# A change to a kernel

A Trainium2 kernel in raw Bass. Each change is traced through the code before it is run; then its result is given, and at the end why.

## The inputs

The reference program's inputs, by name, type and shape:

~~~text
L0_attn_hidden_states: float32 [16, 256, 128]
L0_attn_Wq: float32 [128, 128]
L0_attn_bq: float32 [128]
L0_attn_Wk: float32 [128, 128]
L0_attn_bk: float32 [128]
L0_attn_Wv: float32 [128, 128]
L0_attn_bv: float32 [128]
L0_attn_W1: float32 [128, 128]
L0_attn_b1: float32 [128]
L0_attn_W2: float32 [128, 16]
L0_attn_b2: float32 [16]
L0_ffn_router_w: float32 [32, 128]
L0_ffn_router_bias: float32 [32]
L0_ffn_gate_w: float32 [32, 128, 128]
L0_ffn_up_w: float32 [32, 128, 128]
L0_ffn_down_w: float32 [32, 128, 128]
L0_ffn_sgate_w: float32 [512, 128]
L0_ffn_sup_w: float32 [512, 128]
L0_ffn_sdown_w: float32 [128, 512]
L1_attn_ln1_g: float32 [128]
L1_attn_ln1_b: float32 [128]
L1_attn_ln2_g: float32 [128]
L1_attn_ln2_b: float32 [128]
L1_attn_time_decay: float32 [128]
L1_attn_time_first: float32 [128]
L1_attn_time_mix_k: float32 [128]
L1_attn_time_mix_v: float32 [128]
L1_attn_time_mix_r: float32 [128]
L1_attn_att_Wk: float32 [128, 128]
L1_attn_att_Wv: float32 [128, 128]
L1_attn_att_Wr: float32 [128, 128]
L1_attn_att_Wo: float32 [128, 128]
L1_attn_cm_k: float32 [128]
L1_attn_cm_r: float32 [128]
L1_attn_ffn_Wk: float32 [512, 128]
L1_attn_ffn_Wr: float32 [128, 128]
L1_attn_ffn_Wv: float32 [128, 512]
L1_ffn_shared_w1: float32 [512, 128]
L1_ffn_shared_w2: float32 [128, 512]
L1_ffn_experts_w1: float32 [8, 512, 128]
L1_ffn_experts_w2: float32 [8, 128, 512]
L1_ffn_gate_w: float32 [8, 128]
~~~

## The kernel

This version passes the check below. Parts that the changes do not touch are left out, as marked.

~~~python
import itertools
from contextlib import ExitStack
import numpy as np
import concourse.bass as bass
from concourse import mybir
F32 = mybir.dt.float32
F32R = mybir.dt.float32r
BF16 = mybir.dt.bfloat16
I32 = mybir.dt.int32
ALU = mybir.AluOpType
ACT = mybir.ActivationFunctionType
AX = mybir.AxisListType
P = 128
NB, T = 16, 256
TILES = NB * T // P
GROUPS = 8
TPG = TILES // GROUPS
# ... lines 18 to 20 left out
N = TILES * P
# ... lines 22 to 44 left out
def pipelined(eng, n, step):
    assert n % 2 == 0
    step(0, 0)
    with eng.Fori(0, n // 2 - 1) as i2:
# ... lines 49 to 54 left out
def groups(eng, group):
    group(0, True)
    with eng.Fori(1, GROUPS) as g:
# ... lines 58 to 64 left out
class Chain:
    def __init__(self, eng, sem, base=0):
        self.eng, self.sem, self.base, self.n = eng, sem, base, 0
# ... lines 68 to 70 left out
    def wait(self):
        self.eng.wait_ge(self.sem, FROM + self.base + self.n)
# ... lines 73 to 75 left out
def build(nc, a, out):
    top = ExitStack()
    with top:
# ... lines 79 to 90 left out
        def plain_semaphore(name):
# ... lines 92 to 105 left out
        h_tok = keep("h_tok", N)
# ... lines 107 to 196 left out
        with ExitStack() as s:
            x_loaded = [semaphore("x_loaded") for _ in range(XPARTS)]
            made = semaphore("constants_made")
            with nc.Block() as block:
                @block.sync
                def _(sp):
                    per = NB // XPARTS
                    for i in range(XPARTS):
                        sp.dma_start(x_tok[:, i * per * T:(i + 1) * per * T].rearrange("p (b u c) -> p b u c", u=TPB, c=P),
# ... lines 206 to 226 left out
def attention0(nc, a, env):
    x_tok, y_tok, h_tok = env["x_tok"], env["y_tok"], env["h_tok"]
    ident, ones = env["ident"], env["ones"]
    phase = ExitStack()
    with phase:
# ... lines 232 to 243 left out
        with ExitStack() as s:
            def tb(name, cols, dt=F32, rows=P):
                return s.enter_context(nc.sbuf_tensor(name, [rows, cols], dt))
            sem = lambda n: env["semaphore"](n)
# ... lines 248 to 256 left out
            rows_fm = {"q": h_tok, "k": y_tok}
# ... lines 258 to 277 left out
            with nc.Block() as block:
                @block.sync
                def _(sp):
                    for n in w:
                        sp.dma_start(w[n][:, :], a[n]).then_inc(weights, 16)
                    for n in b:
                        sp.dma_start(b[n][:, :], a[n]).then_inc(weights, 16)
                    for i, n in enumerate("qk"):
                        sp.dma_start(w_qk[:, i * P:(i + 1) * P], a["W" + n]).then_inc(weights, 16)
                        sp.dma_start(b_qk[:, i * P:(i + 1) * P],
                                     a["b" + n].rearrange("c o -> o c").partition_broadcast(P)).then_inc(weights, 16)
                    sp.wait_ge(cleared, FROM + 4)
                    for r in range(2):
                        sp.dma_start(w2[:, r * HR:r * HR + HEADS], a["W2"]).then_inc(weights, 16)
                        sp.dma_start(b2[r * HR:r * HR + HEADS, :], a["b2"]).then_inc(weights, 16)
                    for rows, done in zip(env["sorted_rows"], env["rows_cleared"]):
                        for x in rows:
                            sp.dma_start(x.rearrange("(p n) c -> p n c", p=P),
# ... lines 296 to 305 left out
                def _(pe):
                    env["transposes"](pe, h_tok, ps[6:8], rows_ready, fm_ps, fm_sb, range(GPH))
                    pe.wait_ge(weights, FROM + WLOADS * 16)
                    hf = h_fm[:, :].rearrange("p (b t l) -> p l b t", t=HI, l=LO)
                    for half in range(2):
# ... lines 311 to 322 left out
                        if not half:
                            env["transposes"](pe, h_tok, ps[6:8], rows_ready, fm_ps, fm_sb, range(GPH, GROUPS))
# ... lines 325 to 395 left out
                def _(dve):
# ... lines 397 to 414 left out
                    def normed(g):
                        for t in range(g * TPG, (g + 1) * TPG):
                            last = nc.vector.tensor_scalar(h_tok[:, t * P:(t + 1) * P], x_tok[:, t * P:(t + 1) * P],
# ... lines 418 to 490 left out
            sem = lambda n: env["semaphore"](n)
# ... lines 492 to 745 left out
                        signs = quad >= QS // 2
                        if quad == 0:
                            pe.wait_ge(masks_dve, FROM + (b_ + 1) * (QS // 2))
                            pe.wait_ge(vals_ready, FROM + b_ + 1)
                            pe.wait_ge(sums_out, FROM + b_)
                        if quad == QS // 2:
                            pe.wait_ge(masks_act, FROM + (b_ + 1) * (QS // 2))
                            for ic in range(TPB):
                                for j in range(TPB):
                                    vo = (j * HEADS + HALF) * HV
                                    nc.tensor.matmul(pso[ic * 2 + 1][:, 0:HALF * HV], ones_bf[:, :],
                                                     vals[parity][:, vo:vo + HALF * HV], start=(j == 0), stop=False,
                                                     skip_group_check=True)
                        for h in range(HQ):
                            head = quad * HQ + h
                            o = (head % HALF) * HV
                            for ic in range(TPB):
                                for j in range(TPB):
                                    vo = (j * HEADS + head) * HV
                                    last = nc.tensor.matmul(
                                        pso[ic * 2 + head // HALF][:, o:o + HV],
                                        mask[parity][quad][j][:, h * T + ic * P:h * T + ic * P + P],
                                        vals[parity][:, vo:vo + HV], start=(j == 0 and not signs),
                                        stop=(j == TPB - 1), skip_group_check=True)
                        last.then_inc(masked, 1)
                    def step(b_, parity):
                        now, before = not is_at(b_, NB), not is_at(b_, 0)
                        if now:
                            spread_q(b_, 0)
                        if before:
                            mask_values(b_ - 1, 1 - parity, 0)
                            mask_values(b_ - 1, 1 - parity, 1)
                        if now:
                            spread_q(b_, 2)
                        if before:
                            mask_values(b_ - 1, 1 - parity, 2)
                            mask_values(b_ - 1, 1 - parity, 3)
                        if now:
                            spread_q(b_, 1)
                            spread_q(b_, 3)
                    pipelined(pe, NB, step)
WE0, WE1 = 3 * P, 2 * CH1 * P
BIG = float(2 ** 30)
def routed(nc, a, env, layer):
    x_tok, y_tok, h_tok, ident = (env[n] for n in ("x_tok", "y_tok", "h_tok", "ident"))
    stats, mean, rstd, spread = (env[n] for n in ("stats", "mean", "rstd", "spread"))
    gated = layer == 0
    E, K, SH, WE = ((E0, K0, SH0, WE0), (E1, K1, CH1, WE1))[layer]
    pre = f"e{layer}_"
    LW = E + 8
    NP, PT, GPP = 2, TILES // 2, GROUPS // 2
    PE_COLS = PT * E
    JT = -(-(K * PT + E - 1) // TPG) * TPG
    JQ = JT // TPG
    QUADS = NP * JQ
    ROWS = JT * P
    SU = GROUPS * SH
    XB, YB, GB, LAG = 4, 4, 4 if gated else 8, 6 if gated else 5
    TURN_AT = (9, 12, 15, 18)
    AT_TOTALS, AT_RANKS, AT_OWNERS = (17, 19, 22) if gated else (23, 26, 29)
    xs, cleared = env["sorted_rows"][layer], env["rows_cleared"][layer]
    assert ROWS == (ROWS0, ROWS1)[layer]
    ys = [nc.dram_tensor(f"{pre}ys{i}", (ROWS, P), F32, kind="Internal").ap() for i in range(1 if gated else NP)]
    if gated:
        assert ROWS == ROWS0
        ys.append(env["ys0"])
    OVER = NP - 1 if gated else NP
    with ExitStack() as s:
        def tb(name, cols, dt=F32, rows=P):
            return s.enter_context(nc.sbuf_tensor(pre + name, [rows, cols], dt))
        def bank(name, n=1):
            return s.enter_context(nc.psum_tensor(pre + "ps_" + name, [P, n * GW], F32))
        sem = lambda n: env["semaphore"](pre + n)
        plain = lambda n: env["plain_semaphore"](pre + n)
        SPLIT = (("sgate0", SH * P), ("sup0", SH * P)) if gated else (("sw1", SH * P),)
        w_hi = {n: tb(n + "_hi", c, F32R) for n, c in SPLIT}
        w_lo = {n: tb(n + "_lo", c, F32R) for n, c in SPLIT}
        w_down = tb("w_down", SH * P)
        w_all = tb("w_all", E * WE)
        router, bias = tb("router", E), tb("bias", E) if gated else None
        if gated:
            scale_y, shift_y, shift_x = tb("scale_y", TILES), tb("shift_y", TILES), tb("shift_x", TILES)
        else:
            scale_y, shift_y, shift_x = env["scale_y1"], env["shift_y1"], env["shift_x1"]
        ADDED, SCALED, NORMED = (0, 0, 0) if gated else (GPP, 2, 2)
        logits, left = tb("logits", PT * LW), tb("left", PT * LW)
        best, chosen, total = tb("best", PT * 8), tb("chosen", PT * 8), tb("total", PT)
        mask = tb("mask", PE_COLS, BF16)
        later, ones_bf = tb("later", P, BF16), tb("ones_bf", P, BF16)
        flow, one_row = tb("flow", PE_COLS), tb("one_row", E)
        count, padded, ends, base = (tb(n, E) for n in ("count", "padded", "ends", "base"))
        upto = tb("upto", PE_COLS)
        tile_start, below, owner = tb("tile_start", 1), tb("below", E), tb("owner", 1)
        gates, places = tb("gates", TILES * E), tb("places", TILES * E)
        place8 = tb("place8", TILES * 8)
        rows_of = env["rows_of0"] if gated else tb("rows_of", TILES * K, I32)
        tile_cols = tb("tile_cols", NP * JT, I32, rows=1)
        pick, weight = tb("pick", PE_COLS), env["weight0"] if gated else tb("weight", K * TILES)
        hidden, h_turned = ([tb(f"{n}{i}", GW) for i in range(2)] for n in ("hidden", "h_turned"))
        silu = [tb(f"silu{i}", GW) for i in range(2)] if gated else None
        x_rows = [tb(f"x_rows{i}", GW) for i in range(XB)]
        w_stage = x_rows[:len(SPLIT)]
        OWN = 4 if gated else GROUPS
        h_hi, h_lo = ([tb(f"{n}{i}", GW, F32R) for i in range(OWN)] for n in ("h_hi", "h_lo"))
        h_fm = [tb(f"h_fm{i}", GW) for i in range(OWN)]
        with ExitStack() as lent:
            def early(name, dt=F32):
                return [lent.enter_context(nc.sbuf_tensor(f"{pre}{name}{g}", [P, GW], dt)) for g in range(OWN, GROUPS)]
            h_hi, h_lo, h_fm = h_hi + early("h_hi", F32R), h_lo + early("h_lo", F32R), h_fm + early("h_fm")
        y_rows = [tb(f"y_rows{i}", GW) for i in range(YB)]
        got = [tb(f"got{i}", K * P) for i in range(GB)]
        x_turned = [tb(f"x_turned{i}", GW) for i in range(2)]
        L = logits[:, :].rearrange("p (t e) -> p t e", e=LW)
        R = left[:, :].rearrange("p (t e) -> p t e", e=LW)
        B = best[:, :].rearrange("p (t e) -> p t e", e=8)
        C = chosen[:, :].rearrange("p (t e) -> p t e", e=8)
        M = mask[:, :].rearrange("p (t e) -> p t e", e=E)
        G = gates[:, :].rearrange("p (t e) -> p t e", e=E)
        PL = places[:, :].rearrange("p (t e) -> p t e", e=E)
        P8 = place8[:, :].rearrange("p (t e) -> p t e", e=8)
        if gated:
            ps_gu = [bank(f"gu{i}", 2) for i in range(2)]
            ps_x = [bank(f"x{i}") for i in range(2)]
            ps_h, ps_y = bank("h"), bank("y")
            ps_t, ps_l, ps_count, ps_sum = ps_x[0], ps_x[1], ps_h, [ps_y]
        else:
            ps_up, ps_hh, ps_yy = ([bank(f"{n}{i}") for i in range(2)] for n in ("up", "h", "y"))
            ps_x, ps_l = [bank("x")], bank("l")
            ps_t, ps_count, ps_sum = ps_x[0], ps_hh[0], ps_yy
        small, big, staged = map(sem, ("small", "big", "staged"))
        hi_made, lo_made, constants = map(sem, ("hi_made", "lo_made", "constants"))
        y_scaled, y_normed, x_added, x_scaled = map(sem, ("y_scaled", "y_normed", "x_added", "x_scaled"))
        stats_own, root_own, hi_sb, table_read = map(sem, ("stats_own", "root_own", "hi_sb", "table_read"))
        h_ready, fm_ps, fm_sb, lo_sb, logit_ps, logit_sb = map(
            sem, ("h_ready", "fm_ps", "fm_sb", "lo_sb", "logit_ps", "logit_sb"))
        shifted, exped, mask_ready, counted, summed, ranked, placed, owner_ready, owner_ps = map(
            sem, ("shifted", "exped", "mask_ready", "counted", "summed", "ranked", "placed", "owner_ready", "owner_ps"))
        dve_own, gate_ps, up_ps, silu_ready, hidden_ready, sum_ps, sum_out = map(
            sem, ("dve_own", "gate_ps", "up_ps", "silu_ready", "hidden_ready", "sum_ps", "sum_out"))
        scattered = [plain(f"scattered{i}") for i in range(GROUPS)]
        loaded = [sem(f"loaded{i}") for i in range(XB)]
        stored = [sem(f"stored{i}") for i in range(YB)]
        gathered = [plain(f"gathered{i}") for i in range(GB)]
        x_ps, x_sb, first_ps, t_silu, t_hidden, h_ps, h_sb, y_ps, y_sb = map(
            sem, ("x_ps", "x_sb", "first_ps", "t_silu", "t_hidden", "h_ps", "h_sb", "y_ps", "y_sb"))
        combined, own = sem("combined"), sem("own")
        c_loaded = sem("c_loaded") if gated else None
        normed, x_ready = sem("normed"), sem("x_ready")
        x_stats_done = sem("x_stats_done") if gated else sem("out_stored")
        def tile(x, t):
            return x[:, t * P:(t + 1) * P]
        def group(x, g):
            return x[:, g * GW:(g + 1) * GW]
        with nc.Block() as block:
            @block.sync
            def _(sp):
                sp.dma_start(router[:, :], a["router" if gated else "gate_w1"]).then_inc(small, 16)
                if gated:
                    sp.dma_start(bias[:, :], a["router_bias"].partition_broadcast(P)).then_inc(small, 16)
                for i, (n, c) in enumerate(SPLIT):
                    sp.dma_start(w_stage[i][:, :], a[n]).then_inc(staged, 16)
                sp.dma_start(w_down[:, :], a["sdown0" if gated else "sw2"]).then_inc(big, 16)
                WC = E // 4 * WE
                for i in range(4):
                    sp.dma_start(w_all[:, i * WC:(i + 1) * WC],
                                 a["w0" if gated else "w1"][:, i * WC:(i + 1) * WC]).then_inc(big, 16)
                if gated:
                    for n in RWKV_IN:
                        sp.dma_start(env["c_in"][n][:, :], a[n]).then_inc(c_loaded, 16)
                sp.wait_ge(lo_made, FROM + len(SPLIT))
                for n in range(QUADS + LAG):
                    if n < QUADS:
                        part, q = divmod(n, JQ)
                        if q == 0:
                            for g in range(part * GPP, (part + 1) * GPP):
                                sp.wait_ge(scattered[g], 16 * TPG * K)
                        if n >= XB:
                            sp.wait_ge(x_ps, FROM + n - XB + 1)
                        sp.dma_start(x_rows[n % XB][:, :].rearrange("p (t c) -> p t c", c=P),
                                     xs[part][q * GW:(q + 1) * GW].rearrange("(t p) c -> p t c", p=P)).then_inc(
                                         loaded[n % XB], 16)
                    if n >= LAG:
                        m = n - LAG
                        sp.wait_ge(y_sb, FROM + m + 1)
                        sp.dma_start(ys[m // JQ][m % JQ * GW:(m % JQ + 1) * GW].rearrange("(t p) c -> p t c", p=P),
                                     y_rows[m % YB][:, :].rearrange("p (t c) -> p t c", c=P)).then_inc(stored[m % YB], 16)
                if not gated:
                    for g in range(GROUPS):
                        sp.wait_ge(x_ready, FROM + g + 1)
                        sp.dma_start(env["out"][g * BPG:(g + 1) * BPG].rearrange("b (u p) c -> p b u c", p=P),
                                     group(x_tok, g).rearrange("p (b u c) -> p b u c", u=TPB, c=P)).then_inc(
                                         x_stats_done, 16)
                    sp.wait_ge(x_stats_done, FROM + 16 * GROUPS)
                else:
                    for i in range(YB):
                        sp.wait_ge(stored[i], FROM + 16 * ((QUADS - 1 - i) // YB + 1))
                    sp.wait_ge(c_loaded, FROM + 16 * len(RWKV_IN))
            @block.gpsimd
            def _(pool):
                nc.gpsimd.memset(ones_bf[:, :], 1.0).then_inc(constants, 1)
                nc.gpsimd.memset(later[:, :], -1.0).then_inc(constants, 1)
                nc.gpsimd.memset(one_row[:, :], 1.0).then_inc(constants, 1)
                flow3 = flow[:, :].rearrange("p (e t) -> p e t", t=PT)
                nc.gpsimd.memset(flow3[:, :, 0:1], 0.0).then_inc(constants, 1)
                nc.gpsimd.memset(flow3[:, :, 1:PT], 1.0).then_inc(constants, 1)
                nc.gpsimd.iota(tile_start[:, 0:1], pattern=[[P * P, 1]], base=0, channel_multiplier=P,
                               allow_small_or_imprecise_dtypes=True).then_inc(constants, 1)
                pool.wait_ge(constants, FROM + 6)
                nc.gpsimd.affine_select(out=later[:, :], in_=later[:, :], compare_op=ALU.is_ge, fill=0.0, base=0,
                                        pattern=[[-1, P]], channel_multiplier=1).then_inc(constants, 1)
                for i, (n, c) in enumerate(SPLIT):
                    pool.wait_ge(staged, FROM + 16 * len(SPLIT))
                    nc.gpsimd.tensor_copy(w_hi[n][:, :], w_stage[i][:, :]).then_inc(hi_made, 1)
                    pool.wait_ge(hi_made, FROM + i + 1)
                    nc.gpsimd.tensor_tensor(w_lo[n][:, :], w_stage[i][:, :], w_hi[n][:, :].bitcast(F32),
                                            ALU.subtract).then_inc(lo_made, 1)
                if gated:
                    env["renew_semaphores"](pool)
                pool.wait_ge(cleared, 16 * NP)
                for part in range(NP):
                    pool.wait_ge(placed, FROM + part + 1)
                    for t in range(part * PT, (part + 1) * PT):
                        for k in range(K):
# ... lines 969 to 976 stand in the diff
                        pool.wait_ge(stored[i], FROM + 16 * ((last - 1 - i) // YB + 1))
                    for t in range(part * PT, (part + 1) * PT):
                        if t >= GB:
                            pool.wait_ge(combined, FROM + t - GB + 1)
                        for k in range(K):
                            nc.gpsimd.indirect_dma_start(
                                out=got[t % GB][:, k * P:(k + 1) * P], out_offset=None, in_=ys[part],
                                in_offset=bass.IndirectOffsetOnAxis(ap=rows_of[:, t * K + k:t * K + k + 1], axis=0),
                                bounds_check=ROWS - 1).then_inc(gathered[t % GB], 16)
            @block.tensor
            def _(pe):
                def turn(g):
                    if g >= NORMED:
                        pe.wait_ge(h_ready, FROM + g + 1 - NORMED)
                    pe.wait_ge(fm_sb, FROM + g)
                    for t in range(TPG):
                        last = nc.tensor.transpose(ps_t[:, t * P:(t + 1) * P], tile(h_tok, g * TPG + t), ident[:, :])
                    last.then_inc(fm_ps, 1)
                def route(g):
                    if g == 0:
                        pe.wait_ge(small, FROM + (32 if gated else 16))
                    pe.wait_ge(fm_sb, FROM + g + 1)
                    i = g % GPP
                    if i == 0 and g:
                        pe.wait_ge(owner_ps, FROM + g // GPP)
                        pe.wait_ge(table_read, FROM + g // GPP)
                    for t in range(TPG):
                        last = nc.tensor.matmul(ps_l[:, (i * TPG + t) * E:(i * TPG + t + 1) * E],
                                                h_fm[g][:, t * P:(t + 1) * P], router[:, :], start=True, stop=True)
                    last.then_inc(logit_ps, 1)
                def totals(part):
                    if part == 0:
                        pe.wait_ge(constants, FROM + 7)
                    pe.wait_ge(mask_ready, FROM + part + 1)
                    nc.tensor.matmul(ps_count[:, 0:PE_COLS], ones_bf[:, :], M.rearrange("p t e -> p e t"),
                                     start=True, stop=True).then_inc(counted, 1)
                def ranks(part):
                    pe.wait_ge(summed, FROM + part + 1)
                    nc.tensor.matmul(ps_count[:, 0:PE_COLS], later[:, :], mask[:, :], start=True, stop=True).then_inc(ranked, 1)
                def owners(part):
                    pe.wait_ge(owner_ready, FROM + part + 1)
                    nc.tensor.matmul(ps_l[0:1, 0:P], owner[:, :], ident[:, :], start=True, stop=True).then_inc(owner_ps, 1)
                def products(dst, name, o, g):
                    wh, wl = w_hi[name][:, o:o + P], w_lo[name][:, o:o + P]
                    nc.tensor.matmul(dst, wl, h_hi[g][:, :], start=True, stop=False)
                    nc.tensor.matmul(dst, wh, h_lo[g][:, :], start=False, stop=False)
                    return nc.tensor.matmul(dst, wh, h_hi[g][:, :], start=False, stop=True)
                def shared_first(n):
                    g, i = divmod(n, SH)
                    if n == 0:
                        pe.wait_ge(lo_made, FROM + len(SPLIT))
                    if i == 0:
                        pe.wait_ge(lo_sb, FROM + g + 1)
                    pe.wait_ge(hidden_ready, FROM + max(n - 1, 0))
# ... lines 1031 to 1095 left out
                def gate_up(n):
                    pe.reg_load(cols[n % 3], tile_cols[0:1, n * TPG:(n + 1) * TPG])
                    pe.wait_ge(x_sb, FROM + n + 1)
                    pe.wait_ge(t_hidden, FROM + max(n - 1, 0))
                    for t in range(TPG):
                        col = pe.snap(cols[n % 3][t], min_val=0, max_val=top)
                        last = nc.tensor.matmul(ps_gu[n % 2][:, t * 2 * P:(t + 1) * 2 * P],
                                                x_turned[n % 2][:, t * P:(t + 1) * P], at(w_all, col, 2 * P),
                                                start=True, stop=True)
                    last.then_inc(first_ps, 1)
                def turn_h(n):
                    pe.wait_ge(t_hidden, FROM + n + 1)
                    pe.wait_ge(h_sb, FROM + n)
                    for t in range(TPG):
                        o = slice(t * P, (t + 1) * P)
                        last = nc.tensor.transpose(ps_h[:, o], hidden[n % 2][:, o], ident[:, :])
                    last.then_inc(h_ps, 1)
                def down(n):
                    pe.wait_ge(h_sb, FROM + n + 1)
                    pe.wait_ge(y_sb, FROM + n)
                    for t in range(TPG):
                        o = slice(t * P, (t + 1) * P)
                        col = pe.snap(cols[n % 3][t], min_val=0, max_val=top)
                        last = nc.tensor.matmul(ps_y[:, o], h_turned[n % 2][:, o], at(w_all, col + 2 * P, P),
                                                start=True, stop=True)
                    last.then_inc(y_ps, 1)
                def up_wide(n):
                    q, t = divmod(n, TPG)
                    if t == 0:
                        pe.reg_load(cols[q % 2], tile_cols[0:1, n:n + TPG])
                        pe.wait_ge(x_sb, FROM + q + 1)
                    pe.wait_ge(t_hidden, FROM + max(n - 1, 0))
                    col = pe.snap(cols[q % 2][t], min_val=0, max_val=top)
                    nc.tensor.matmul(ps_up[n % 2][:, :], x_turned[q % 2][:, t * P:(t + 1) * P], at(w_all, col, CH1 * P),
                                     start=True, stop=True).then_inc(first_ps, 1)
                def turn_wide(n):
                    pe.wait_ge(t_hidden, FROM + n + 1)
                    pe.wait_ge(h_sb, FROM + max(n - 1, 0))
                    for i in range(CH1):
                        o = slice(i * P, (i + 1) * P)
                        last = nc.tensor.transpose(ps_hh[n % 2][:, o], hidden[n % 2][:, o], ident[:, :])
                    last.then_inc(h_ps, 1)
                def down_wide(n):
                    q, t = divmod(n, TPG)
                    pe.wait_ge(h_sb, FROM + n + 1)
                    if t == 0:
                        pe.wait_ge(y_sb, FROM + max(q - 1, 0))
                    for i in range(CH1):
                        col = pe.snap(cols[q % 2][t], min_val=0, max_val=top)
                        last = nc.tensor.matmul(ps_yy[q % 2][:, t * P:(t + 1) * P], h_turned[n % 2][:, i * P:(i + 1) * P],
                                                at(w_all, col + (CH1 + i) * P, P), start=(i == 0), stop=(i == CH1 - 1),
                                                skip_group_check=True)
                    last.then_inc(y_ps, 1)
                turn_x(0)
                if gated:
# ... lines 1151 to 1160 stand in the diff
                    for n in range(QUADS * TPG + 2):
                        if n < QUADS * TPG:
                            up_wide(n)
                        if 1 <= n <= QUADS * TPG:
                            turn_wide(n - 1)
                        if n % TPG == 1 and n // TPG + 1 < QUADS:
                            turn_x(n // TPG + 1)
                        if n >= 2:
                            down_wide(n - 2)
            def combine_slot(n):
                part, i = divmod(n, JQ if gated else JT)
                i -= 5 if gated else 10
                return (part - 1) * PT + i if part and 0 <= i < PT else None
            @block.scalar
            def _(act):
                def norm_y(g):
                    act.wait_ge(y_scaled, FROM + 1)
                    for t in range(g * TPG, (g + 1) * TPG):
                        last = nc.scalar.activation(tile(y_tok, t), tile(y_tok, t), ACT.Identity,
                                                    bias=shift_y[:, t:t + 1], scale=scale_y[:, t:t + 1])
                    last.then_inc(y_normed, 1)
                def norm_x(g):
                    if g // 2 >= SCALED:
                        act.wait_ge(x_scaled, FROM + g // 2 + 1 - SCALED)
                    for t in range(g * TPG, (g + 1) * TPG):
                        last = nc.scalar.activation(tile(h_tok, t), tile(x_tok, t), ACT.Identity,
                                                    bias=shift_x[:, t:t + 1], scale=rstd[:, t:t + 1])
                    last.then_inc(h_ready, 1)
                def turned(g):
                    act.wait_ge(fm_ps, FROM + g + 1)
                    nc.scalar.activation(h_fm[g][:, :], ps_t[:, :], ACT.Copy).then_inc(fm_sb, 1)
                def high(g):
                    act.wait_ge(fm_sb, FROM + g + 1)
                    nc.scalar.activation(h_hi[g][:, :], h_fm[g][:, :], ACT.Copy).then_inc(hi_sb, 1)
                def exps(part):
                    act.wait_ge(shifted, FROM + part + 1)
                    dst = G[:, part * PT:(part + 1) * PT]
                    nc.scalar.activation(dst, dst, ACT.Exp).then_inc(exped, 1)
                def shared(n):
                    if gated:
                        act.wait_ge(gate_ps, FROM + n + 1)
                        act.wait_ge(hidden_ready, FROM + max(n - 1, 0))
                        nc.scalar.activation(silu[n % 2][:, :], ps_gu[n % 2][:, 0:GW], ACT.Silu).then_inc(silu_ready, 1)
                    else:
                        act.wait_ge(up_ps, FROM + n + 1)
                        act.wait_ge(sum_ps, FROM + max(n - 1, 0))
                        nc.scalar.activation(hidden[n % 2][:, :], ps_up[n % 2][:, :], ACT.Silu).then_inc(hidden_ready, 1)
                if gated:
                    for g in range(GPP + 2):
                        norm_y(g)
                    norm_x(0)
                else:
                    norm_x(2)
                for g in range(GPP):
                    if g + 1 < GPP and g + 1 > NORMED:
# ... lines 1216 to 1221 left out
                    turned(GPP + 1)
                    for g in range(GPP + 2):
                        high(g)
                    exps(0)
                    for g in range(GPP + 2, GROUPS):
                        norm_y(g)
                    for g in range(GPP + 2, GROUPS):
                        norm_x(g)
                        turned(g)
                        high(g)
                    for n in range(SU):
                        shared(n)
                        if n == 4:
                            exps(1)
                else:
                    for g in range(GPP):
                        high(g)
                    norm_y(GPP)
                    norm_y(GPP + 1)
                    exps(0)
                    for n in range(SU):
                        shared(n)
                        if n < 2:
                            norm_y(GPP + 2 + n)
                        if n + 2 in TURN_AT:
                            norm_x(GPP + TURN_AT.index(n + 2))
                        if n in TURN_AT:
                            turned(GPP + TURN_AT.index(n))
                            high(GPP + TURN_AT.index(n))
                        if n == 21:
                            exps(1)
                act.wait_ge(hidden_ready, FROM + SU)
                act.wait_ge(sum_ps, FROM + SU)
                def x_out(q):
                    act.wait_ge(x_ps, FROM + q + 1)
                    act.wait_ge(first_ps, FROM + max(q - 1, 0) * (1 if gated else TPG))
                    nc.scalar.activation(x_turned[q % 2][:, :], ps_x[q % len(ps_x)][:, :], ACT.Copy).then_inc(x_sb, 1)
                def silu_out(n):
                    act.wait_ge(first_ps, FROM + n + 1)
                    if gated:
                        act.wait_ge(t_hidden, FROM + max(n - 1, 0))
                        nc.scalar.activation(silu[n % 2][:, :].rearrange("p (t c) -> p t c", c=P),
                                             ps_gu[n % 2][:, :].rearrange("p (t c) -> p t c", c=2 * P)[:, :, 0:P],
                                             ACT.Silu).then_inc(t_silu, 1)
                    else:
                        act.wait_ge(h_ps, FROM + max(n - 1, 0))
                        nc.scalar.activation(hidden[n % 2][:, :], ps_up[n % 2][:, :], ACT.Silu).then_inc(t_hidden, 1)
                def h_out(n):
                    act.wait_ge(h_ps, FROM + n + 1)
                    act.wait_ge(y_ps, FROM + max(n - 1, 0))
                    nc.scalar.activation(h_turned[n % 2][:, :], (ps_h if gated else ps_hh[n % 2])[:, :],
                                         ACT.Copy).then_inc(h_sb, 1)
                x_out(0)
                steps = QUADS if gated else QUADS * TPG
# ... lines 1276 to 1285 stand in the diff
            def _(dve):
                c = Chain(dve, dve_own)
                cs, cr = Chain(dve, stats_own), Chain(dve, root_own)
                def add_x(g):
                    dve.wait_ge(y_normed, FROM + g + 1 - ADDED)
                    nc.vector.tensor_tensor(group(x_tok, g), group(x_tok, g), group(y_tok, g), ALU.add).then_inc(x_added, 1)
                    yield
                    dve.wait_ge(x_added, FROM + g + 1 - ADDED)
                    for t in range(g * TPG, (g + 1) * TPG):
                        cs.mark(nc.vector.bn_stats(stats[:, t * 6:t * 6 + 6], tile(x_tok, t)))
                        yield
                def x_scales(pair):
                    t0, t1 = 2 * pair * TPG, 2 * (pair + 1) * TPG
                    own_var, own_tmp = rstd[:, t0:t1], spread[:, t0:t1]
                    cs.wait()
                    yield from env["merge_steps"](cr, stats[:, t0 * 6:t1 * 6], mean[:, t0:t1], own_var, own_tmp, P // 2)
                    cr.mark(nc.vector.tensor_scalar(own_tmp, own_var, 1.0 / P, LN_EPS, ALU.mult, ALU.add))
                    yield
                    cr.wait()
                    yield from env["inverse_root_steps"](cr, rstd[:, t0:t1], own_tmp, env["root_tmp"][:, t0:t1])
                    nc.vector.scalar_tensor_tensor(shift_x[:, t0:t1], mean[:, t0:t1], -1.0, rstd[:, t0:t1], ALU.mult,
                                                   ALU.mult).then_inc(x_scaled, 1)
                def adds(*which):
                    for g in which:
                        yield from add_x(g)
                def split(g):
                    dve.wait_ge(hi_sb, FROM + g + 1)
                    nc.vector.tensor_tensor(h_lo[g][:, :], h_fm[g][:, :], h_hi[g][:, :].bitcast(F32),
                                            ALU.subtract).then_inc(lo_sb, 1)
                def logits_in(part):
                    dve.wait_ge(logit_ps, FROM + (part + 1) * GPP)
                    src = ps_l[:, 0:PE_COLS].rearrange("p (t e) -> p t e", e=E)
                    if gated:
                        ins = nc.vector.tensor_tensor(L[:, :, 0:E], src, bias[:, :].unsqueeze(1).broadcast_to([P, PT, E]),
                                                      ALU.add)
                    else:
                        ins = nc.vector.tensor_copy(L[:, :, 0:E], src)
                    ins.then_inc(logit_sb, 1)
                    dve.wait_ge(logit_sb, FROM + part + 1)
                def choose(part):
                    t0, t1 = part * PT, (part + 1) * PT
                    g = G[:, t0:t1]
                    logits_in(part)
                    yield
                    for t in range(PT):
                        c.mark(nc.vector.max(B[:, t], L[:, t, 0:E]))
                        if t % 8 == 7:
                            yield
                    c.wait()
                    first = B[:, :, 0:1].broadcast_to([P, PT, E])
                    nc.vector.tensor_tensor(g, L[:, :, 0:E], first, ALU.subtract).then_inc(shifted, 1)
                    c.link(nc.vector.tensor_copy(C[:, :, 0:K], B[:, :, 0:K]))
                    for t in range(PT):
                        c.mark(nc.vector.match_replace(R[:, t], C[:, t], L[:, t], -OUTSIDE))
                        if t % 4 == 3:
# ... lines 1341 to 1344 left out
                def shares(part):
                    g = G[:, part * PT:(part + 1) * PT]
# ... lines 1347 to 1351 left out
                    c.link(nc.vector.tensor_tensor(g, g, total[:, :].unsqueeze(2).broadcast_to([P, PT, E]), ALU.mult))
                def bases(part):
                    dve.wait_ge(counted, FROM + part + 1)
                    here = ps_count[:, 0:PE_COLS]
                    tot = here.rearrange("p (e t) -> p e t", t=PT)
# ... lines 1357 to 1364 left out
                def place(part):
                    t0, t1 = part * PT, (part + 1) * PT
# ... lines 1367 to 1369 left out
                    c.link(nc.vector.tensor_tensor(PL[:, t0:t1], upto[:, :].rearrange("p (e t) -> p t e", t=PT), rank, ALU.add))
# ... lines 1371 to 1374 left out
                    c.link(nc.vector.tensor_scalar(rows_of[:, t0 * K:t1 * K].rearrange("p (t k) -> p t k", k=K),
                                                   P8[:, t0:t1, 0:K], -1.0, None, ALU.add))
# ... lines 1377 to 1384 left out
                def weigh(part):
                    t0, t1 = part * PT, (part + 1) * PT
                    g = G[:, t0:t1]
                    pick3 = pick[:, :].rearrange("p (t e) -> p t e", e=E)
                    for k in range(K):
                        c.link(nc.vector.tensor_tensor(pick3, PL[:, t0:t1], P8[:, t0:t1, k:k + 1].broadcast_to([P, PT, E]),
# ... lines 1391 to 1478 left out
                def combine(t):
                    dve.wait_ge(gathered[t % GB], 16 * K * (t // GB + 1))
                    y = tile(y_tok, t)
                    for k in range(K):
# ... lines 1483 to 1485 left out
                        if k < K - 1:
# ... lines 1487 to 1534 left out
                steps = QUADS + 2 if gated else QUADS * TPG + 2
                for n in range(steps):
                    if gated:
                        if n < QUADS:
# ... lines 1539 to 1551 left out
                for t in range((NP - 1) * PT, OVER * PT):
# ... lines 1553 to 1555 left out
                if gated:
                    dve.wait_ge(x_stats_done, FROM + PT)
def rwkv(nc, a, env):
    x_tok, y_tok, h_tok, ident = env["x_tok"], env["y_tok"], env["h_tok"], env["ident"]
# ... lines 1560 to 1564 left out
    with ExitStack() as s:
# ... lines 1566 to 1573 left out
        sem = lambda n: env["semaphore"]("c_" + n)
# ... lines 1575 to 1598 left out
        GPP, PT, GB = GROUPS // 2, TILES // 2, 2 * TPG
# ... lines 1600 to 1625 left out
        def tile(x, g, t):
            return x[:, (g * TPG + t) * P:(g * TPG + t + 1) * P]
        def col(x, g, t):
            return x[:, g * TPG + t:g * TPG + t + 1]
        with nc.Block() as block:
            @block.sync
            def _(sp):
                for n in ("ffn_Wk", "ffn_Wv"):
                    sp.dma_start(mats[n][:, :], a[n]).then_inc(loaded, 16)
                sp.wait_ge(loaded, FROM + 32)
            @block.vector
            def _(dve):
# ... lines 1638 to 1737 left out
                def attended(g):
                    dve.wait_ge(o_ps, FROM + g + 1)
                    dve.wait_ge(h_rows, FROM + g + 1)
                    nc.vector.tensor_tensor(group(h_tok, g), ps_o[:, :], group(h_tok, g), ALU.add).then_inc(o_sb, 1)
                    dve.wait_ge(o_sb, FROM + g + 1)
                    dve.wait_ge(rows2, FROM + g)
                    env["group_stats"](cn, group(h_tok, g), g_stats)
# ... lines 1745 to 1755 left out
                def rows_out(g):
                    dve.wait_ge(prod_ready, FROM + g + 1)
                    nc.vector.scalar_tensor_tensor(group(y_tok, g), prod[:, :], 0.5, group(h_tok, g), ALU.mult,
# ... lines 1759 to 1766 left out
                def gathered_in(j):
                    g = GPP + j
                    for t in range(g * TPG, (g + 1) * TPG):
                        dve.wait_ge(gathered[t % GB], 16 * K0 * ((t - PT) // GB + 1))
# ... lines 1771 to 1806 left out
                def front_y():
                    dve.wait_ge(stats_done, FROM + PT)
                    yield from front_root(stats[:, 0:PT * 6], mean[:, 0:PT], scale_y1[:, 0:PT], spread[:, 0:PT],
                                          shift_y1[:, 0:PT], front_scaled, slice(0, PT))
                def front_x(half):
                    t0, t1 = half * PT // 2, (half + 1) * PT // 2
# ... lines 1813 to 1825 left out
                def second_stream(n):
                    if 0 <= n - 1 < GPP:
                        yield from tail_added(n - 1)
                    if n in (2, 4):
                        yield from row_scales(PT + (n - 2) * TPG, PT + n * TPG)
# ... lines 1831 to 1855 left out
            def _(act):
                nc.scalar.activation(decay[:, :], vec["time_decay"][:, :], ACT.Exp).then_inc(derived, 1)
                def rows_in(g):
# ... lines 1859 to 1863 left out
                    for t in range(TPG):
                        last = nc.scalar.activation(tile(h_tok, g, t), tile(x_tok, g, t), ACT.Identity,
# ... lines 1866 to 1908 left out
                def rows_mid(g):
                    act.wait_ge(scaled2, FROM + g + 1)
                    for t in range(TPG):
                        last = nc.scalar.activation(tile(y_tok, g, t), tile(h_tok, g, t), ACT.Identity,
# ... lines 1913 to 1925 left out
                def front_norm_x(g):
                    act.wait_ge(front_ready, FROM + g // 2 + 1)
                    for t in range(TPG):
                        last = nc.scalar.activation(tile(h_tok, g, t), tile(x_tok, g, t), ACT.Identity,
# ... lines 1930 to 1967 left out
            def _(pool):
                for t in range(PT, TILES):
                    if t - PT >= GB:
                        pool.wait_ge(combined, FROM + ((t - PT - GB) // TPG + 1) * TPG)
                    for k in range(K0):
                        nc.gpsimd.indirect_dma_start(
                            out=got[t % GB][:, k * P:(k + 1) * P], out_offset=None, in_=env["ys0"],
                            in_offset=bass.IndirectOffsetOnAxis(ap=rows_of0[:, t * K0 + k:t * K0 + k + 1], axis=0),
                            bounds_check=ROWS0 - 1).then_inc(gathered[t % GB], 16)
# ... lines 1977 to 2081 left out
~~~

## The check

Each version is built for the chip and then run in the instruction-level simulator with its race detector on. The run must end, and the outputs must be finite and agree with the reference within bounds. A version can fail by a data race, a semaphore race, a deadlock, NaN or inf, wrong values, a read of memory that it has not written, or a refusal by the build. The simulator fills memory that was never written with NaN and refuses most reads of bytes that still belong to an earlier tile.

## Change 1, to the kernel above

~~~diff
--- before.py
+++ after.py
@@ -969,8 +969,9 @@
                             nc.gpsimd.indirect_dma_start(
                                 out=xs[part], out_offset=bass.IndirectOffsetOnAxis(ap=rows_of[:, t * K + k:t * K + k + 1], axis=0),
                                 in_=tile(h_tok, t), in_offset=None, bounds_check=ROWS - 1).then_inc(scattered[t // TPG], 16)
-                        if (t + 1) * K % 8 == 0:
-                            pool.wait_ge(scattered[t // TPG], 16 * K * (t % TPG + 1))
+                        u = t - 8 // K
+                        if (t + 1) * K % 8 == 0 and u >= part * PT:
+                            pool.wait_ge(scattered[u // TPG], 16 * K * (u % TPG + 1))
                 for part in range(OVER):
                     last = (part + 1) * JQ
                     for i in range(YB):
@@ -1151,10 +1152,10 @@
                     for n in range(QUADS + 2):
                         if n < QUADS:
                             gate_up(n)
+                        if 1 <= n <= QUADS:
+                            turn_h(n - 1)
                         if n + 1 < QUADS:
                             turn_x(n + 1)
-                        if 1 <= n <= QUADS:
-                            turn_h(n - 1)
                         if n >= 2:
                             down(n - 2)
                 else:
@@ -1276,10 +1277,10 @@
                 for n in range(steps + 1):
                     if n < steps:
                         silu_out(n)
+                    if n:
+                        h_out(n - 1)
                     if gated and n + 1 < QUADS:
                         x_out(n + 1)
-                    if n:
-                        h_out(n - 1)
                     if not gated and n % TPG == 1 and n // TPG + 1 < QUADS:
                         x_out(n // TPG + 1)
             @block.vector
~~~

### Trace

1. The hunks in order.
   - Hunk 1, GpSimd scatter loop: the throttle wait moves from tile `t` to `u = t - 8 // K` and is dropped where `u < part * PT`. It touches `scattered[0..7]`; `xs`, `h_tok` and `rows_of` are read or written by the same DMAs as before.
   - Hunk 2, TensorE gated loop: `turn_h(n - 1)` moves ahead of `turn_x(n + 1)` (`ps_h`, `ps_x`, `h_ps`, `x_ps`).
   - Hunk 3, ScalarE: `h_out(n - 1)` moves ahead of `x_out(n + 1)` (`h_turned`, `x_turned`, `h_sb`, `x_sb`).

2. Constants. `TILES` = 16*256/128 = 32, `TPG` = 4, `PT` = 16, `GPP` = 4. The values of `K0`, `K1`, `E0` and `E1` are in left-out lines. Printed lines bound `K0`. `PE_COLS = PT * E` must fit one bank of 512 fp32 for the `totals` matmul, so E is at most 32. In the gated layer `combine_slot` yields part 0's 16 tiles only at `i` = 5..20 of part 1, and the closing range `(NP-1)*PT, OVER*PT` is empty with `OVER` = 1. So `JQ` is at least 21, `JT` at least 84, and `K*16 + E - 1` at least 81. With E at most 32, `K0` must be at least 4.

3. Does the old throttle leave anything in flight at its wait? With K = 4 it fires at t = 1: 8 DMAs have been issued, all on `scattered[0]`, total 128, and the wait asks 16*4*2 = 128. At t = 3 the total is 256 and the wait asks 256. Each wait needs every increment issued so far on that semaphore, so it is unambiguous.

4. The new throttle with K = 4: 8 // K = 2. At t = 1, u = -1 and no wait runs. At t = 3, u = 1 and the wait is `scattered[0] >= 128`, but tiles 0 to 3 have issued 16 DMAs onto `scattered[0]`, 256 in all. At t = 5, u = 3 and `scattered[0] >= 256` is the full count. At t = 7, u = 5 and `scattered[1] >= 128` stands against 256 issued. The last trip, t = 31, has u = 29 and `scattered[7] >= 128` against 256. Every second wait is therefore partial. With K = 8 the same happens: u = t - 1, and at t = 1 the wait is 128 with 256 issued. Only K = 2 would align u with a complete group, and step 2 excludes that for layer 0.

5. Can the 128 come from the wrong DMAs? No wait separates tile 1's DMAs from those of tiles 2 and 3. The Trainium skill's DMA page says that engines finish independently, and that two DMAs in flight sharing a semaphore let the later one's early increments fill the earlier one's count. Queue order does not repair this. So 128 may be made up of increments from tiles 2 and 3 while tile 0 or 1 is unfinished, which is a wait that different increments can meet.

6. Does data get hurt by it? SyncE still waits `scattered[g], 16 * TPG * K` for each group of the part before it reads `xs[part]`, and 256 is the full total. The final tiles left unwaited by GpSimd are covered there. The values are sound; the ambiguous wait remains.

7. Do the TensorE and ScalarE moves deadlock? At n = 1: `turn_h(0)` needs `t_hidden` 1, fed by `silu_out(0)` in ScalarE trip 0. `h_out(0)` then needs `h_ps` 1, now issued before `turn_x(2)`. `x_out(2)` needs `x_ps` 3 and `first_ps` 1, which `gate_up(0)` gives. At a middle n = 10: `turn_h(9)` needs `h_sb` 9 from `h_out(8)` in trip 9; `h_out(9)` needs `y_ps` 8 from `down(7)`, TensorE trip 9. At the last trip, n = QUADS, only `turn_h`, `h_out` and `down` remain. Both queues move in the same sense and no cycle appears among the printed waits. The bodies of `turn_x` and the VectorE loop are left out.

8. Buffer reuse after the moves: `x_turned[(n+1)%2]` was last read by `gate_up(n-1)`, covered by `first_ps >= n`. `h_turned[(n-1)%2]` was last read by `down(n-3)`, covered by `y_ps >= n-2`. `ps_h` is covered by the `h_sb` wait in `turn_h`. These waits travel inside the moved functions.

9. Weighing: the reorderings appear sound, and operands, shapes and space are unchanged. The partial waits on `scattered` occur on every schedule, first in layer 0 at t = 3, and a checker of semaphore ordering should report them although the later data would come out right. The forecast is a semaphore race. The remaining doubt is that `K0` is inferred and the body of `plain_semaphore` is left out.

Verdict before the run: it fails with a semaphore race (chance of passing: 14 in 100).

### Result

The version failed with a semaphore race.

~~~text
SemaphoreRace: Pool (I-2868) waits for semaphore $220 e0_scattered0_118 >= 128, which can be met by Pool (I-2820) (incremented it to 16), Pool (I-2823) (incremented it to 32), Pool (I-2826) (incremented it to 48), Pool (I-2829) (incremented it to 64), Pool (I-2832) (incremented it to 80), Pool (I-2835) (incremented it to 96), Pool (I-2838) (incremented it to 112), Pool (I-2841) (incremented it to 128) and also by Pool (I-2844) (incremented it to 144), Pool (I-2847) (incremented it to 160), Pool (I-2850) (incremented it to 176), Pool (I-2853) (incremented it to 192), Pool (I-2856) (incremented it to 208), Pool (I-2859) (incremented it to 224), Pool (I-2862) (incremented it to 240), Pool (I-2865) (incremented it to 256): on hardware the wait may pass after either.
~~~

## Trying a fix

Steps 4 and 5 found this. With `K` = 4, Pool I-2868 is the t = 3 wait: `e0_scattered0_118 >= 128` against sixteen increments, I-2820 to I-2865, up to 256. The repair keeps the lag but waits only where `u` closes a group, also across parts.

~~~diff
--- before.py
+++ after.py
@@ -971,5 +971,5 @@
                                 in_=tile(h_tok, t), in_offset=None, bounds_check=ROWS - 1).then_inc(scattered[t // TPG], 16)
                         u = t - 8 // K
-                        if (t + 1) * K % 8 == 0 and u >= part * PT:
+                        if (t + 1) * K % 8 == 0 and u >= 0 and (u + 1) % TPG == 0:
                             pool.wait_ge(scattered[u // TPG], 16 * K * (u % TPG + 1))
                 for part in range(OVER):
~~~

At t = 5 the wait asks `scattered[0]` for 256, its whole total, and tiles 4 and 5 count on `scattered[1]`; every later throttle wait is likewise complete. With `K` = 4 at most 24 scatters are outstanding, while `rwkv` already issues 32 gathers before its first wait. `u >= 0` keeps that bound across the parts. What remains is a second fault in the reordered TensorE and ScalarE loops, whose neighbours are partly left out, which seems unlikely. Chance of passing: 88 in 100.

The patched version passed the check.

The run confirms the patch in the simulator; the patched version was not run on a chip. The patch cures the fault. For "With `K` = 4" the try relies on a left-out value: at `K` = 8 the failing wait stands at t = 1, and up to 40 scatters, not 24, are outstanding; the targets stay complete. Given up are the change's waits inside a group; the wait at the start of part 1 for the last group of part 0, which the change had dropped, is back.

## Why change 1 failed

By the Trainium skill's DMA page, DMAs in flight on one semaphore can fill each other's counts. Among such DMAs, an increment left out of the count is safe only if it comes after the wait, or after the counted increments. Originally each throttle wait asked for everything issued on its semaphore.

On a chip the wait may pass early. Harm to data is unlikely (not run); no printed line settles the effect on the Pool descriptor ring.

The trace in hindsight. The forecast was right. Step 4 decided it, and step 5 gave the mechanism.

Three side remarks are inexact, and none touches the verdict. Step 4 says that only K = 2 would align `u` with a complete group, but K = 1 would too (at t = 15, u = 7); step 2 excludes both for layer 0. Step 7 calls n = QUADS the last trip, but the TensorE loop `range(QUADS + 2)` has one more, which runs only `down`. Step 7 also has `t_hidden` fed by `silu_out(0)`, but in the gated layer that function raises `t_silu`; what raises `t_hidden` there stands in left-out lines.

Step 2 inferred `K0` of at least 4 from `combine_slot` and the bank limit, because its value is left out. The message fits 4 but does not settle it: with K = 8 the wait at t = 1 would also ask 128 against 256 issued. The fault is the same either way. Steps 7 and 8 clear the `turn_h` and `h_out` reorderings, resting partly on left-out bodies. The patched version keeps both and passed the check, which settles that doubt for the simulator, though neither was run alone. Step 6, that data stays sound, is supported by SyncE's full-count waits, but the failing version's data was not compared.

To carry over. When a DMA throttle is changed to lag behind issue, compare each wait's target with all increments already issued on that semaphore. Where a target is below that total and nothing orders the uncounted increments after the counted ones, either wait only where it reaches the full count, or arrange the semaphores so that chunks in flight together do not share one.
